# A change to a kernel

A Trainium2 kernel in raw Bass. Each change is traced through the code before it is run; then its result is given, and at the end why.

## The inputs

From the reference program:

~~~python
kernel_name = 'mk_sandwich_d1_jaxref_r8_9dc564'
~~~

The reference program's inputs, by name, type and shape:

~~~text
L0_attn_x: float32 [8, 256, 128]
L0_attn_W_qkv: float32 [128, 384]
L0_attn_b_qkv: float32 [384]
L0_attn_W_out: float32 [128, 128]
L0_attn_b_out: float32 [128]
L0_attn_rel_bias: float32 [257, 16]
L0_ffn_w1_w: float32 [512, 128]
L0_ffn_w1_s: float32 [512]
L0_ffn_w2_w: float32 [512, 128]
L0_ffn_w2_s: float32 [512]
L0_ffn_h1_w: float32 [512, 512]
L0_ffn_h1_s: float32 [512]
L0_ffn_h2_w: float32 [512, 512]
L0_ffn_h2_s: float32 [512]
L0_ffn_w3_w: float32 [128, 512]
L0_ffn_w3_s: float32 [128]
~~~

## The kernel

This version passes the check below. Parts that the changes do not touch are left out, as marked.

~~~python
import concourse.bass as bass
from concourse import mybir
# ... lines 3 to 8 stand in the diff
H, DK = 16, 8
HID = 512
P = 128
EPS = 1e-5
TOK = B * S
NT = TOK // P
TPB = S // P
MAX_REL = 128
REL = 2 * MAX_REL + 1
WIN = P + S
EXT = WIN + P - 1
CH = 512
NCH = TOK // CH
TPC = CH // P
NK = HID // P
PAIRS = H // 2
GROUPS = H // 4
HALF = H // 2
PARTS = 4
KROWS = PARTS * DK
# ... lines 29 to 34 stand in the diff
    n = ap.shape[-1]
    return bass.AP(tensor=ap.tensor, offset=ap.offset + n - 1, ap=[list(ap.ap[0]), [-1, n]])
def reverse_rows(ap):
    (row, m), (_, n) = ap.ap[1], ap.ap[2]
    return bass.AP(tensor=ap.tensor, offset=ap.offset + n - 1, ap=[list(ap.ap[0]), [row, m], [-1, n]])
def build(nc, x, wq, wk, wv, bq, bk, bv, wo, bo, ext, ext_max, w1, s1, w2, s2, h1, h1s, h2, h2s, w3, w3s,
          ident_in, out):
    ctx = ExitStack()
    with ctx:
        def sb(name, shape, dt=F32):
            return ctx.enter_context(nc.sbuf_tensor(name, shape, dt))
        def sem(name):
            return ctx.enter_context(nc.semaphore(name))
        ident = sb("ident", [P, P])
        identr = sb("identr", [P, P], F32R)
        wq_sb = sb("wq_sb", [P, D])
        wk_sb = sb("wk_sb", [P, D])
        wv_sb = sb("wv_sb", [P, D])
        wo_sb = sb("wo_sb", [P, D])
# ... lines 54 to 60 stand in the diff
        rstd = sb("rstd", [P, TPC])
# ... lines 62 to 77 stand in the diff
        ring = sb("ring", [P, PRING * 4 * S])
        probs = ring[:, :].rearrange("p (a k j n) -> p a k j n", a=PRING, k=2, j=2)
        bias_raw = ring[:, 0:2 * 4 * WIN].rearrange("p (a h c) -> p a h c", a=2, h=4)
        oT = big[:, H * WIN:H * WIN + 2 * GROUPS * S].rearrange(
            "p (a g n) -> p a g n", a=2, g=GROUPS)
        qk_f = big[:, H * WIN:H * WIN + 2 * CH].rearrange("p (a n) -> p a n", a=2)
# ... lines 84 to 102 stand in the diff
        misc = ctx.enter_context(nc.psum_tensor("misc", [P, 512], F32))
        bank = [st[0][:, 0, :], st[0][:, 1, :], st[1][:, 0, :], st[1][:, 1, :],
                ms[0][:, :, :].rearrange("p a n -> p (a n)"), ms[1][:, :, :].rearrange("p a n -> p (a n)"),
                pv[:, :], misc[:, :]]
        HBANK = ((0, 1, 2, 3), (4, 5, 6, 3))
        q_dram = nc.dram_tensor("q_parts", (2, P, TOK), F32, kind="Internal").ap()
        k_dram = nc.dram_tensor("k_parts", (2, P, TOK), F32, kind="Internal").ap()
        x_in = sem("x_in")
# ... lines 111 to 117 stand in the diff
        bias_hi_set = sem("bias_hi_set")
        bias_lo_set = sem("bias_lo_set")
        dve_order = sem("dve_order")
        var_set = sem("var_set")
# ... lines 122 to 136 left out
        ms_read = sem("ms_read")
        mT_ready = sem("mT_ready")
        mrow_set = sem("mrow_set")
        st_ready = sem("st_ready")
        exp_done = sem("exp_done")
        pv_ready = sem("pv_ready")
        oT_set = sem("oT_set")
# ... lines 144 to 147 left out
        y_ready = sem("y_ready")
        y_read = sem("y_read")
        y_norm = sem("y_norm")
        x1_set = sem("x1_set")
# ... lines 152 to 179 stand in the diff
            for c in range(NCH):
                sp.dma_start(xs[:, c * TPC:(c + 1) * TPC, :], xv[:, c * TPC:(c + 1) * TPC, :]).then_inc(x_in, 16)
# ... lines 182 to 189 stand in the diff
            for g in range(4):
                if g >= 2:
                    sp.wait_ge(bias_hi_set, g - 1)
                    sp.wait_ge(bias_lo_set, g - 1)
                sp.dma_start(bias_raw[:, g % 2, :, :],
                             bass.AP(tensor=ext.tensor, offset=4 * g * EXT,
                                     ap=[[1, P], [EXT, 4], [1, WIN]])).then_inc(raw_in[g % 2], 16)
                if g == 1:
                    with sp.Fori(0, NCH) as c:
                        tok = bass.ds(c * CH, CH)
                        sp.wait_ge(qk_hi_set, c * 2 + 2)
                        sp.dma_start(q_dram[0, :, tok], qk_hi[:, 0, :].bitcast(F32)).then_inc(parts_out, 16)
                        sp.dma_start(k_dram[0, :, tok], qk_hi[:, 1, :].bitcast(F32)).then_inc(parts_out, 16)
                        sp.wait_ge(qk_lo_set, c * 2 + 2)
                        sp.dma_start(q_dram[1, :, tok], qk_lo[:, 0, :].bitcast(F32)).then_inc(parts_out, 16)
                        sp.dma_start(k_dram[1, :, tok], qk_lo[:, 1, :].bitcast(F32)).then_inc(parts_out, 16)
                    sp.wait_ge(parts_out, NCH * PARTS_OUT)
                    sp.wait_ge(const_set, 4)
            def load_rows(b, par, half):
                for c in range(PARTS):
                    r = 2 * 32 * half + DK * c
                    for rows, dram, part in ((q_rows, q_dram, c // 2), (k_rows, k_dram, c % 2)):
                        src = dram[part, 64 * half:64 * (half + 1), bass.ds(b * S, S)]
                        sp.dma_start(rows[r:r + DK, par, :, :].bitcast(F32),
                                     src.rearrange("(t d) n -> d t n", d=DK)).then_inc(rows_in[half][par], 16)
            def load_mrow(b, par, half):
                sp.wait_ge(mrow_set, b * 2 + 1 + half)
                r = 64 * half + KROWS
                sp.dma_start(q_rows[r:r + 1, par, :, :].bitcast(F32), mrow[:, half, :].bitcast(F32)).then_inc(mrow_in[half], 16)
# ... lines 219 to 222 left out
            def batch(b, par, more=True, ahead=True):
                load_mrow(b, par, 1)
                if ahead:
                    sp.wait_ge(st_ready, b * PAIRS + PAIRS // 2)
                    load_rows(b + 2, par, 0)
                if more:
                    load_mrow(b + 1, 1 - par, 0)
                if ahead:
                    sp.wait_ge(st_ready, b * PAIRS + PAIRS)
                    load_rows(b + 2, par, 1)
            with sp.Fori(0, (B - 2) // 2) as i:
                batch(i * 2, 0)
                batch(i * 2 + 1, 1)
# ... lines 236 to 245 stand in the diff
            sp.wait_ge(out_done, NCH * 16)
        @block.gpsimd
        def _(pool):
            nc.gpsimd.memset(mhalf[:, :], -0.5).then_inc(const_set, 1)
            pool.wait_ge(const_set, 1)
            nc.gpsimd.memset(vx[:, :, :, DK:VC], 1.0).then_inc(const_set, 1)
            for n, r in ((2, KROWS), (3, 64 + KROWS)):
                pool.wait_ge(const_set, n)
                nc.gpsimd.memset(k_rows[r:r + 1, :, :, :].bitcast(F32), 1.0).then_inc(const_set, 1)
            def inv_std(n, width):
                pool.wait_ge(var_set, n)
                nc.gpsimd.tensor_tensor(rstd[:, 0:width], mv[:, 0:width, 1], mhalf[:, 0:width],
                                        ALU.pow).then_inc(rstd_set, 1)
            pool.wait_ge(const_set, 4)
            with pool.Fori(0, NCH) as c:
                inv_std(c + 1, TPC)
            for g in range(4):
                pool.wait_ge(bias_hi_set, g + 1)
                nc.gpsimd.tensor_tensor(bias_lo[:, 4 * g:4 * g + 4, :], reverse_rows(bias_raw[:, g % 2, :, :]),
                                        bias_hi[:, 4 * g:4 * g + 4, :].bitcast(F32),
                                        ALU.subtract).then_inc(bias_lo_set, 1)
            pool.wait_ge(v_set, NCH)
            def keep_near(b, par):
                nc.gpsimd.tensor_copy(v_near[:, par, :, :, :],
                                      vx[:, bass.ds(b * TPB, TPB), :, :]).then_inc(v_near_set, 1)
            keep_near(0, 0)
            keep_near(1, 1)
            def batch(b, par):
                pool.wait_ge(pv_ready, b * GROUPS + GROUPS)
                keep_near(b + 2, par)
                inv_std(b * 2 + NCH + 1, TPB)
                inv_std(b * 2 + NCH + 2, TPB)
            with pool.Fori(0, (B - 2) // 2) as i:
                batch(i * 2, 0)
                batch(i * 2 + 1, 1)
# ... lines 281 to 286 stand in the diff
        def _(dve):
            nc.vector.memset(pv[:, :], 0.0).then_inc(psum_zeroed, 1)
            dve.wait_ge(qkv_w_in, 160)
            nc.vector.tensor_copy(identr[:, :], ident[:, :]).then_inc(identr_set, 1)
            held = [0]
            def hold(semaphore, value):
                dve.wait_ge(semaphore, value)
                if not isinstance(value, int):
                    held[0] += 1
                    nc.vector.memset(pad[0:1, held[0] % PADS:held[0] % PADS + 1], 0.0)
            def moments(src, tiles, base):
                for t in range(tiles):
                    last = nc.vector.bn_stats(stats[:, t, :], src(t))
                last.then_inc(dve_order, 1)
                hold(dve_order, base + 1)
                for t in range(tiles):
                    last = nc.vector.bn_aggr(mv[:, t, :], stats[:, t, :])
                last.then_inc(dve_order, 1)
                dve.wait_ge(dve_order, base + 2)
                nc.vector.tensor_scalar(mv[:, 0:tiles, 1], mv[:, 0:tiles, 1], EPS, None, ALU.add).then_inc(var_set, 1)
            def normalize(dst, src, t):
                return nc.vector.tensor_scalar(dst, src, mv[:, t, 0:1], rstd[:, t:t + 1], ALU.subtract, ALU.mult)
            scale = float(1.0 / DK ** 0.5)
            dve.wait_ge(x_in, NCH * 16)
            dve.wait_ge(const_set, 4)
            def chunk(c, first=False):
# ... lines 313 to 317 left out
                for t in range(TPC):
                    last = normalize(xn[:, t, :], tile(t), t)
# ... lines 320 to 342 left out
            def maxima(b, s):
                for it in range(TPB):
                    hold(ms_ready, b * (2 * PAIRS) + (2 * s + it + 1))
                    for k in range(2):
                        h = 2 * s + k
                        col = P - it * P
                        last = nc.vector.tensor_tensor_reduce(
# ... lines 350 to 353 left out
            def weigh(b, it):
                dve.wait_ge(o_ready, b * TPB + it + 1)
# ... lines 356 to 359 left out
                nc.vector.tensor_tensor(
                    on[:, it, :].rearrange("p (h d) -> p h d", h=H), heads[:, :, 0:DK],
                    rsum[:, :].rearrange("p (h o) -> p h o", o=1).broadcast_to((P, H, DK)),
                    ALU.mult).then_inc(on_set, 1)
            def attn_moments(b):
                dve.wait_ge(y_ready, b + 1)
                nc.vector.tensor_tensor(y[:, :, :], misc[:, 0:TPB * D].rearrange("p (t d) -> p t d", t=TPB),
                                        bo_bc[:, :].rearrange("p (o d) -> p o d", o=1).broadcast_to((P, TPB, D)),
                                        ALU.add).then_inc(y_read, 1)
                hold(y_read, b + 1)
                moments(lambda t: y[:, t, :], TPB, b * 6 + base + 2)
            def residual(b, tile):
                dve.wait_ge(rstd_set, b * 2 + NCH + 1)
                for t in range(TPB):
                    last = normalize(y[:, t, :], y[:, t, :], t)
                last.then_inc(y_norm, 1)
                dve.wait_ge(y_norm, b + 1)
                xb = xs[:, bass.ds(b * TPB, TPB), :] if not isinstance(b, int) else xs[:, TPB * b:TPB * b + TPB, :]
                nc.vector.tensor_tensor(xb, xb, y[:, :, :], ALU.add).then_inc(x1_set, 1)
                hold(x1_set, b + 1)
                moments(lambda t: xs[:, bass.ds(b * TPB + t, 1), :].rearrange("p o d -> p (o d)"), TPB,
                        b * 6 + base + 4)
            def second_norm(b):
                dve.wait_ge(rstd_set, b * 2 + NCH + 2)
                if not (isinstance(b, int) and b == 0):
                    dve.wait_ge(zT_ready, b)
# ... lines 386 to 395 stand in the diff
                        if s == 5:
# ... lines 397 to 432 stand in the diff
                    last = normalize(xn[:, t, :], xn[:, t, :], t)
                last.then_inc(y3_norm, 1)
# ... lines 435 to 443 stand in the diff
                act.wait_ge(xnT_ready, c + 1)
                if not first:
                    act.wait_ge(v_ready, c)
                nc.scalar.copy(xT[:, :], bank[0]).then_inc(xT_set, 1)
                if not first:
                    act.wait_ge(parts_out, c * PARTS_OUT)
                for i in range(2):
                    act.wait_ge(qk_f_set, c * 2 + (i + 1))
                    nc.scalar.copy(qk_hi[:, i, :], qk_f[:, i, :]).then_inc(qk_hi_set, 1)
            chunk(0, first=True)
            with act.Fori(1, NCH) as c:
                chunk(c)
            for g in range(4):
                act.wait_ge(raw_in[g % 2], 16 * (g // 2 + 1))
                nc.scalar.copy(bias_hi[:, 4 * g:4 * g + 4, :], reverse_rows(bias_raw[:, g % 2, :, :])).then_inc(bias_hi_set, 1)
            def minus_max(b, half):
# ... lines 460 to 462 left out
                nc.scalar.mul(mrow[:, half, :], misc[0:HALF, 0:S], -1.0).then_inc(mrow_set, 1)
            def probabilities(b, s, first=False):
                act.wait_ge(st_ready, b * PAIRS + (s + 1))
                if not (first and s < PRING):
                    act.wait_ge(pv_ready, b * GROUPS + ((s - PRING) // 2 + 1))
                nc.scalar.activation(probs[:, s % PRING, :, :, :].rearrange("p k j n -> p (k j n)"),
                                     st[s % 2][:, :, :].rearrange("p k n -> p (k n)"), ACT.Exp).then_inc(exp_done, 1)
            def keep_weighted(b, par, g):
                act.wait_ge(pv_ready, b * GROUPS + (g + 1))
                nc.scalar.copy(oT[:, par, g, :], pv[:, 0:S]).then_inc(oT_set, 1)
            def keep_onT(b):
                act.wait_ge(onT_ready, b + 1)
# ... lines 475 to 481 stand in the diff
                    if s == 1:
                        minus_max(b, 1)
                    if s == 4 and not first:
# ... lines 485 to 497 stand in the diff
                batch(i * 2 + 2, 0)
            batch(B - 1, 1, more=False)
# ... lines 500 to 522 stand in the diff
            pe.wait_ge(qkv_w_in, 160)
            def chunk(c, first=False):
                pe.wait_ge(xn_set, c + 1)
                if not first:
                    pe.wait_ge(xT_set, c)
                for t in range(TPC):
                    last = nc.tensor.transpose(bank[0][:, t * P:(t + 1) * P], xn[:, t, :], ident[:, :])
                last.then_inc(xnT_ready, 1)
# ... lines 531 to 533 left out
                mm(bank[1], wq_sb[:, :], xT[:, :], start=True, stop=True).then_inc(q_ready, 1)
                mm(bank[2], wk_sb[:, :], xT[:, :], start=True, stop=True).then_inc(k_ready, 1)
                if not first:
                    pe.wait_ge(v_set, c)
                for t in range(TPC):
                    last = mm(bank[3][:, t * P:(t + 1) * P], xT[:, t * P:(t + 1) * P], wv_sb[:, :],
                              start=True, stop=True)
                last.then_inc(v_ready, 1)
# ... lines 542 to 547 left out
            def max_scores(b, par, s, first=False):
                if s % (PAIRS // 2) == 0:
                    pe.wait_ge(rows_in[s // (PAIRS // 2)][par], b * (ROW_DMAS * 8) + ROW_DMAS * (16 - 8 * par))
                for it in range(TPB):
                    if not (first and s == 0):
                        pe.wait_ge(ms_read, b * (2 * PAIRS) + (2 * s + it - 1))
                    for k in range(2):
                        h = 2 * s + k
                        last = mm(ms[it][:, k, :], rows(q_rows, par, h, 0)[:, it * P:(it + 1) * P],
                                  rows(k_rows, par, h, 0), start=True, stop=True)
                    last.then_inc(ms_ready, 1)
            def maxima_T(b, half):
                pe.wait_ge(ms_read, b * (2 * PAIRS) + PAIRS * (half + 1))
                for it in range(TPB):
                    last = mm(misc[0:HALF, it * P:(it + 1) * P], mx[:, it, half * HALF:(half + 1) * HALF],
                              ident[:, :], start=True, stop=True)
                last.then_inc(mT_ready, 1)
            def scores(b, par, s, first=False):
# ... lines 566 to 569 left out
                for k in range(2):
# ... lines 571 to 574 left out
                    for j, jt in enumerate((1, 0)):
                        last = mm(o[:, j * S:(j + 1) * S], rows(k_rows, par, h, 1)[:, jt * P:(jt + 1) * P],
                                  rows(q_rows, par, h, 1), start=False, stop=(j == 1))
                last.then_inc(st_ready, 1)
            def weighted(b, par, g, first=False):
# ... lines 580 to 584 left out
                for j, jt in enumerate((1, 0)):
                    for r in range(4):
                        h = 4 * g + r
                        last = mm(pv[32 * r:32 * r + VC, 0:S], v_near[:, par, jt, h, :],
                                  probs[:, (2 * g + r // 2) % PRING, r % 2, j, :], start=(j == 0), stop=(j == 1))
                last.then_inc(pv_ready, 1)
            def back(b, par, it):
# ... lines 592 to 595 left out
                for g in range(GROUPS):
                    last = nc.tensor.transpose(misc[:, g * P:(g + 1) * P], oT[:, par, g, it * P:(it + 1) * P],
                                               ident[:, :])
                last.then_inc(o_ready, 1)
            def heads_T(b):
                pe.wait_ge(on_set, b * TPB + TPB)
                for it in range(TPB):
                    last = nc.tensor.transpose(misc[:, it * P:(it + 1) * P], on[:, it, :], ident[:, :])
                last.then_inc(onT_ready, 1)
            def project(b):
                pe.wait_ge(onT_set, b + 1)
                for it in range(TPB):
                    last = mm(misc[:, it * P:(it + 1) * P], onT[:, it * P:(it + 1) * P], wo_sb[:, :],
                              start=True, stop=True)
                last.then_inc(y_ready, 1)
            def norm_T(b):
                pe.wait_ge(z_set, b + 1)
                for it in range(TPB):
                    last = nc.tensor.transpose(misc[:, it * P:(it + 1) * P], z[:, it, :], ident[:, :])
                last.then_inc(zT_ready, 1)
            pe.wait_ge(qk_f_set, 2 * NCH)
            pe.wait_ge(v_set, NCH)
            for s in range(PAIRS):
# ... lines 619 to 622 left out
            pe.wait_ge(bias_lo_set, 4)
            pe.wait_ge(psum_zeroed, 1)
            def batch(b, par, first=False, more=True):
                for s in range(PAIRS):
# ... lines 627 to 637 stand in the diff
                    if s >= 2 and s % 2 == 0:
                        weighted(b, par, s // 2 - 1, first)
                    if s == 1 and not first:
                        pe.wait_ge(mrow_set, b * 2 + 2)
                        back(b - 1, 1 - par, 0)
                    if s == 2 and not first:
                        back(b - 1, 1 - par, 1)
                    if s == 3 and not first:
                        heads_T(b - 1)
                    if s == 4 and not first:
                        project(b - 1)
                    if s == 5 and more:
                        if first:
                            pe.wait_ge(mrow_set, 2)
# ... lines 652 to 693 stand in the diff
                            pe.wait_ge(a1_set, c * NK + (k - NK + 1))
# ... lines 695 to 731 stand in the diff
    import concourse.bacc as bacc
    from concourse.bass_utils import run_bass_kernel_spmd
    a = {k.removeprefix("L0_"): np.asarray(v) for k, v in inputs.items()}
    w = a["attn_W_qkv"]
    bqkv = a["attn_b_qkv"]
    rel = np.ascontiguousarray(a["attn_rel_bias"].T)
# ... lines 738 to 744 stand in the diff
        "bq": col(bqkv[0:D]), "bk": col(bqkv[D:2 * D]), "bv": bqkv[None, 2 * D:3 * D],
# ... lines 746 to 754 stand in the diff
    nc = bacc.Bacc("TRN2", target_bir_lowering=False, num_devices=1)
    args = [nc.dram_tensor(k, v.shape, mybir.dt.from_np(v.dtype), kind="ExternalInput").ap() for k, v in arrays.items()]
    out = nc.dram_tensor("out", (TOK, D), F32, kind="ExternalOutput").ap()
    build(nc, *args, out)
    r = run_bass_kernel_spmd(nc, [arrays], core_ids=[0])
    return r.results[0]["out"].reshape(B, S, D)
~~~

## The check

Each version is built for the chip and then run in the instruction-level simulator with its race detector on. The run must end, and the outputs must be finite and agree with the reference within bounds. A version can fail by a data race, a semaphore race, a deadlock, NaN or inf, wrong values, a read of memory that it has not written, or a refusal by the build. The simulator fills memory that was never written with NaN and refuses most reads of bytes that still belong to an earlier tile.

## Change 1, to the kernel above

~~~diff
--- before.py
+++ after.py
@@ -3,6 +3,8 @@
 from contextlib import ExitStack
 F32 = mybir.dt.float32
 F32R = mybir.dt.float32r
+I32 = mybir.dt.int32
+AX = mybir.AxisListType
 ALU = mybir.AluOpType
 ACT = mybir.ActivationFunctionType
 B, S, D = 8, 256, 128
@@ -29,6 +31,9 @@
 VC = DK + 1
 PADS = 128
 PRING = 4
+W1, W2, W_H1, W_H2, W3 = 0, HID, 2 * HID, 2 * HID + NK * HID, 2 * HID + 2 * NK * HID
+WCOLS = W3 + NK * D
+WPIECE = 512
 def windows(ap, start, step, count, width):
     return bass.AP(tensor=ap.tensor, offset=ap.offset + start, ap=[list(ap.ap[0]), [step, count], [1, width]])
 def reverse(ap):
@@ -54,7 +59,6 @@
         bq_sb = sb("bq_sb", [P, 2])
         bv_bc = sb("bv_bc", [P, D])
         bo_bc = sb("bo_bc", [P, D])
-        w3s_bc = sb("w3s_bc", [P, D])
         xs = sb("xs", [P, NT, D])
         stats = sb("stats", [P, TPC, 6])
         mv = sb("mv", [P, TPC, 2])
@@ -62,16 +66,23 @@
         mhalf = sb("mhalf", [P, TPC])
         xn = sb("xn", [P, TPC, D])
         xT = sb("xT", [P, CH])
-        qk_hi = sb("qk_hi", [P, 2, CH], F32R)
-        qk_lo = sb("qk_lo", [P, 2, CH], F32R)
-        q_rows = sb("q_rows", [P, 2, HALF, S], F32R)
-        k_rows = sb("k_rows", [P, 2, HALF, S], F32R)
+        z_parts = sb("z_parts", [P, 2, TOK], F32R)
+        qk_hi = z_parts[:, 0, 0:2 * CH].rearrange("p (i n) -> p i n", i=2)
+        qk_lo = z_parts[:, 1, 0:2 * CH].rearrange("p (i n) -> p i n", i=2)
+        room = sb("room", [P, 2 * H * WIN + 4 * HALF * S], F32R)
+        bias_hi = room[:, 0:H * WIN].rearrange("p (h c) -> p h c", h=H)
+        bias_lo = room[:, H * WIN:2 * H * WIN].rearrange("p (h c) -> p h c", h=H)
+        rows_at = 2 * H * WIN
+        q_rows = room[:, rows_at:rows_at + 2 * HALF * S].rearrange(
+            "p (a h n) -> p a h n", a=2, h=HALF)
+        k_rows = room[:, rows_at + 2 * HALF * S:rows_at + 4 * HALF * S].rearrange(
+            "p (a h n) -> p a h n", a=2, h=HALF)
+        g_parts = room[:, 0:2 * NK * TOK].rearrange("p (a k n) -> p a k n", a=2, k=NK)
+        a1_parts = room[:, 2 * NK * TOK:2 * NK * (TOK + CH)].rearrange("p (a k n) -> p a k n", a=2, k=NK)
         vx = sb("vx", [P, NT, H, VC])
         v_near = sb("v_near", [P, 2, TPB, H, VC])
         big = sb("big", [P, NK * TOK])
         bias_max = big[:, 0:H * WIN].rearrange("p (h c) -> p h c", h=H)
-        bias_hi = sb("bias_hi", [P, H, WIN], F32R)
-        bias_lo = sb("bias_lo", [P, H, WIN], F32R)
         pad = sb("pad", [P, PADS])
         mx = sb("mx", [P, TPB, H])
         mrow = sb("mrow", [HALF, 2, S], F32R)
@@ -84,19 +95,19 @@
         rsum = sb("rsum", [P, H])
         on = sb("on", [P, TPB, D])
         onT = sb("onT", [P, S])
-        y = sb("y", [P, TPB, D])
-        z = sb("z", [P, TPB, D])
-        zT = sb("zT", [P, TOK])
-        w1_sb = sb("w1_sb", [P, HID])
-        w2_sb = sb("w2_sb", [P, HID])
-        h1_sb = sb("h1_sb", [P, NK, HID])
-        h2_sb = sb("h2_sb", [P, NK, HID])
-        w3_sb = sb("w3_sb", [P, NK, D])
+        y_and_z = sb("y_and_z", [P, 2 * TPB * D])
+        y = y_and_z[:, 0:TPB * D].rearrange("p (t d) -> p t d", t=TPB)
+        z = y_and_z[:, TPB * D:2 * TPB * D].rearrange("p (t d) -> p t d", t=TPB)
+        w_hi = sb("w_hi", [P, WCOLS], F32R)
+        w_lo = big[:, 0:WCOLS]
+        w_low_max = sb("w_low_max", [P, WCOLS // WPIECE])
+        w_low_top = sb("w_low_top", [P, 1])
+        w_low_any = sb("w_low_any", [1, 1])
         hs = sb("hs", [P, 4, NK])
-        g0 = big[:, :].rearrange("p (k n) -> p k n", k=NK)
-        a1 = ring[:, 0:NK * CH].rearrange("p (k n) -> p k n", k=NK)
-        a2 = ring[:, NK * CH:2 * NK * CH].rearrange("p (k n) -> p k n", k=NK)
+        w3s_sb = sb("w3s_sb", [P, 1])
+        act_f = ring[:, 0:2 * NK * CH].rearrange("p (a k n) -> p a k n", a=2, k=NK)
         gate = sb("gate", [P, 2, CH])
+        y3T = y_and_z[:, 0:CH]
         st = [ctx.enter_context(nc.psum_tensor(f"st{i}", [P, 2, 2 * S], F32)) for i in range(2)]
         ms = [ctx.enter_context(nc.psum_tensor(f"ms{i}", [P, 2, S], F32)) for i in range(2)]
         pv = ctx.enter_context(nc.psum_tensor("pv", [P, 512], F32))
@@ -111,7 +122,8 @@
         qkv_w_in = sem("qkv_w_in")
         max_bias_in = sem("max_bias_in")
         raw_in = [sem(f"raw_in{i}") for i in range(2)]
-        ffn_w_in = sem("ffn_w_in")
+        scales_in = sem("scales_in")
+        ffn_w_in = [sem(f"ffn_w_in{i}") for i in range(5)]
         const_set = sem("const_set")
         psum_zeroed = sem("psum_zeroed")
         identr_set = sem("identr_set")
@@ -152,28 +164,47 @@
         v_near_set = sem("v_near_set")
         z_set = sem("z_set")
         zT_ready = sem("zT_ready")
-        zT_set = sem("zT_set")
+        z_hi_set = sem("z_hi_set")
+        z_lo_set = sem("z_lo_set")
+        w_hi_set = sem("w_hi_set")
+        w_lo_set = sem("w_lo_set")
+        w_low_max_set = sem("w_low_max_set")
+        w_low_top_set = sem("w_low_top_set")
+        w_low_row = sem("w_low_row")
+        w_low_any_set = sem("w_low_any_set")
         up_ready = sem("up_ready")
         silu_done = sem("silu_done")
-        g0_set = sem("g0_set")
+        gate_set = sem("gate_set")
+        g_hi_set = sem("g_hi_set")
+        g_lo_pool = sem("g_lo_pool")
+        g_lo_dve = sem("g_lo_dve")
         a1_ready = sem("a1_ready")
         a1_set = sem("a1_set")
+        a1_hi_set = sem("a1_hi_set")
+        a1_lo_set = sem("a1_lo_set")
         a2_ready = sem("a2_ready")
         a2_set = sem("a2_set")
+        a2_hi_set = sem("a2_hi_set")
+        a2_lo_set = sem("a2_lo_set")
         y3_ready = sem("y3_ready")
-        y3_read = sem("y3_read")
+        y3T_set = sem("y3T_set")
+        y3_back = sem("y3_back")
+        y3_set = sem("y3_set")
         y3_norm = sem("y3_norm")
         out_set = sem("out_set")
         out_done = sem("out_done")
         block = ctx.enter_context(nc.Block())
+        def layer_parts(c, i, k):
+            if i == 0:
+                return a1_parts[:, 0, k, :], a1_parts[:, 1, k, :]
+            tok = bass.ds(c * CH, CH)
+            return g_parts[:, 0, k, tok], g_parts[:, 1, k, tok]
         ROW_DMAS = 2 * PARTS
         PARTS_OUT = 4 * 16
-        def loop_batches(eng, batch):
-            batch(0, 0)
-            with eng.Fori(0, (B - 2) // 2) as i:
-                batch(i * 2 + 1, 1)
-                batch(i * 2 + 2, 0)
-            batch(B - 1, 1)
+        def matrix_of(piece):
+            return sum(piece * WPIECE >= at for at in (W2, W_H1, W_H2, W3))
+        WPIECES = WCOLS // WPIECE
+        PIECES_AT = ((), (0, 1), (), (2,), (3, 4), (5,), (6, 7), (8, 9, 10))
         @block.sync
         def _(sp):
             xv = x.rearrange("(t p) d -> p t d", p=P)
@@ -182,8 +213,7 @@
                 if c == 0:
                     for dst, src in ((ident, ident_in), (wq_sb, wq), (wk_sb, wk), (wv_sb, wv), (bq_sb[:, 0:1], bq),
                                      (bq_sb[:, 1:2], bk), (bv_bc, bv.broadcast_to((P, D))),
-                                     (wo_sb, wo), (bo_bc, bo.broadcast_to((P, D))),
-                                     (w3s_bc, w3s.broadcast_to((P, D)))):
+                                     (wo_sb, wo), (bo_bc, bo.broadcast_to((P, D))), (w3s_sb, w3s)):
                         sp.dma_start(dst[:, :], src).then_inc(qkv_w_in, 16)
             sp.dma_start(bias_max[:, :, :], bass.AP(tensor=ext_max.tensor, offset=0,
                                                     ap=[[1, P], [EXT, H], [1, WIN]])).then_inc(max_bias_in, 16)
@@ -236,10 +266,11 @@
             batch(B - 2, 0, ahead=False)
             batch(B - 1, 1, more=False, ahead=False)
             ov = out.rearrange("(t p) d -> p t d", p=P)
-            for dst, src in ((w1_sb[:, :], w1), (w2_sb[:, :], w2), (h1_sb[:, :, :], h1), (h2_sb[:, :, :], h2),
-                             (w3_sb[:, :, :], w3), (hs[:, 0, :], s1), (hs[:, 1, :], s2), (hs[:, 2, :], h1s),
-                             (hs[:, 3, :], h2s)):
-                sp.dma_start(dst, src).then_inc(ffn_w_in, 16)
+            for i, (dst, src) in enumerate(((hs[:, 0, :], s1), (hs[:, 1, :], s2), (hs[:, 2, :], h1s), (hs[:, 3, :], h2s))):
+                sp.dma_start(dst, src).then_inc(scales_in, 16)
+            sp.wait_ge(ms_read, B * 2 * PAIRS)
+            for i, (at, src) in enumerate(((W1, w1), (W2, w2), (W_H1, h1), (W_H2, h2), (W3, w3))):
+                sp.dma_start(w_lo[:, at:at + src.shape[-1]], src).then_inc(ffn_w_in[i], 16)
             with sp.Fori(0, NCH) as c:
                 sp.wait_ge(out_set, c + 1)
                 sp.dma_start(ov[:, bass.ds(c * TPC, TPC), :], xs[:, bass.ds(c * TPC, TPC), :]).then_inc(out_done, 16)
@@ -281,6 +312,12 @@
             for b in (B - 2, B - 1):
                 inv_std(b * 2 + NCH + 1, TPB)
                 inv_std(b * 2 + NCH + 2, TPB)
+            with pool.Fori(0, NCH) as c:
+                for k in range(0, NK, 2):
+                    pool.wait_ge(g_hi_set, c * NK + (k + 1))
+                    tok = bass.ds(c * CH, CH)
+                    nc.gpsimd.tensor_tensor(g_parts[:, 1, k, tok], act_f[:, 0, k, :],
+                                            g_parts[:, 0, k, tok].bitcast(F32), ALU.subtract).then_inc(g_lo_pool, 1)
             with pool.Fori(0, NCH) as c:
                 inv_std(c + NCH + 2 * B + 1, TPC)
         @block.vector
@@ -386,10 +423,26 @@
                 for t in range(TPB):
                     last = normalize(z[:, t, :], xs[:, bass.ds(b * TPB + t, 1), :].rearrange("p o d -> p (o d)"), t)
                 last.then_inc(z_set, 1)
+            def z_low(b):
+                dve.wait_ge(z_hi_set, b + 1)
+                tok = bass.ds(b * S, S)
+                nc.vector.tensor_tensor(z_parts[:, 1, tok], misc[:, 0:S], z_parts[:, 0, tok].bitcast(F32),
+                                        ALU.subtract).then_inc(z_lo_set, 1)
+            def weights_low(piece):
+                cols = slice(piece * WPIECE, (piece + 1) * WPIECE)
+                dve.wait_ge(w_hi_set, piece + 1)
+                nc.vector.tensor_tensor(w_lo[:, cols], w_lo[:, cols], w_hi[:, cols].bitcast(F32),
+                                        ALU.subtract).then_inc(w_lo_set, 1)
+                dve.wait_ge(w_lo_set, piece + 1)
+                nc.vector.tensor_reduce(w_low_max[:, piece:piece + 1], w_lo[:, cols], AX.X, ALU.max,
+                                        apply_absolute_value=True).then_inc(w_low_max_set, 1)
             for s in range(PAIRS):
                 maxima(0, s)
             def batch(b, par, post=True, more=True):
                 for s in range(PAIRS):
+                    if not more:
+                        for piece in PIECES_AT[s]:
+                            weights_low(piece)
                     if post:
                         if s in (2, 3):
                             weigh(b - 1, s - 2)
@@ -397,36 +450,59 @@
                             attn_moments(b - 1)
                         if s == 6:
                             residual(b - 1, None)
-                        if s == 7:
-                            second_norm(b - 1)
                     if more:
                         maxima(b + 1, s)
+                    if post and s == 6:
+                        second_norm(b - 1)
+                    if post and s == 7:
+                        z_low(b - 1)
             batch(0, 0, post=False)
             with dve.Fori(0, (B - 2) // 2) as i:
                 batch(i * 2 + 1, 1)
                 batch(i * 2 + 2, 0)
             batch(B - 1, 1, more=False)
+            dve.wait_ge(w_low_max_set, WPIECES)
+            nc.vector.tensor_reduce(w_low_top[:, :], w_low_max[:, :], AX.X, ALU.max).then_inc(w_low_top_set, 1)
             weigh(B - 1, 0)
             weigh(B - 1, 1)
             attn_moments(B - 1)
             residual(B - 1, None)
             second_norm(B - 1)
-            dve.wait_ge(ffn_w_in, 144)
-            with dve.Fori(0, NCH) as c:
+            z_low(B - 1)
+            dve.wait_ge(w_low_row, 1)
+            nc.vector.tensor_reduce(w_low_any[:, :], bank[0][0:1, 0:P], AX.X, ALU.max).then_inc(w_low_any_set, 1)
+            dve.wait_ge(scales_in, 64)
+            def gates(c, first=False):
+                def low(k):
+                    dve.wait_ge(g_hi_set, c * NK + (k + 1))
+                    tok = bass.ds(c * CH, CH)
+                    nc.vector.tensor_tensor(g_parts[:, 1, k, tok], act_f[:, 0, k, :],
+                                            g_parts[:, 0, k, tok].bitcast(F32), ALU.subtract).then_inc(g_lo_dve, 1)
                 for k in range(NK):
                     dve.wait_ge(silu_done, c * NK + (k + 1))
+                    if not first:
+                        if k % 2 == 0:
+                            dve.wait_ge(g_lo_pool, c * (NK // 2) + (k // 2 - NK // 2 + 1))
+                        else:
+                            hold(g_lo_dve, c * (NK // 2) + (k // 2 - NK // 2 + 1))
                     nc.vector.scalar_tensor_tensor(
-                        out=g0[:, k, bass.ds(c * CH, CH)], in0=bank[2 * k + 1], scalar=hs[:, 1, k:k + 1],
-                        in1=gate[:, k % 2, :], op0=ALU.mult, op1=ALU.mult).then_inc(g0_set, 1)
+                        out=act_f[:, 0, k, :], in0=bank[2 * k + 1], scalar=hs[:, 1, k:k + 1],
+                        in1=gate[:, k % 2, :], op0=ALU.mult, op1=ALU.mult).then_inc(gate_set, 1)
+                    if k == 2:
+                        low(1)
+                low(3)
+            gates(0, first=True)
+            with dve.Fori(1, NCH) as c:
+                gates(c)
             base3 = base + 6 * B
-            def last_norm(c, first=False):
-                if not first:
-                    dve.wait_ge(out_set, c)
-                dve.wait_ge(y3_ready, c + 1)
-                nc.vector.tensor_tensor(xn[:, :, :], bank[7].rearrange("p (t d) -> p t d", t=TPC),
-                                        w3s_bc[:, :].rearrange("p (o d) -> p o d", o=1).broadcast_to((P, TPC, D)),
-                                        ALU.mult).then_inc(y3_read, 1)
-                hold(y3_read, c + 1)
+            def layer_low(c, i):
+                for k in range(NK):
+                    dve.wait_ge((a1_hi_set, a2_hi_set)[i], c * NK + (k + 1))
+                    hi, lo = layer_parts(c, i, k)
+                    nc.vector.tensor_tensor(lo, act_f[:, i, k, :], hi.bitcast(F32),
+                                            ALU.subtract).then_inc((a1_lo_set, a2_lo_set)[i], 1)
+            def last_norm(c):
+                dve.wait_ge(y3_set, c + 1)
                 moments(lambda t: xn[:, t, :], TPC, c * 2 + base3)
                 dve.wait_ge(rstd_set, c + (NCH + 2 * B + 1))
                 for t in range(TPC):
@@ -435,9 +511,13 @@
                 dve.wait_ge(y3_norm, c + 1)
                 xc = xs[:, bass.ds(c * TPC, TPC), :]
                 nc.vector.tensor_tensor(xc, xc, xn[:, :, :], ALU.add).then_inc(out_set, 1)
-            last_norm(0, first=True)
+            layer_low(0, 0)
+            layer_low(0, 1)
             with dve.Fori(1, NCH) as c:
-                last_norm(c)
+                layer_low(c, 0)
+                layer_low(c, 1)
+                last_norm(c - 1)
+            last_norm(NCH - 1)
         @block.scalar
         def _(act):
             def chunk(c, first=False):
@@ -475,7 +555,11 @@
                 nc.scalar.copy(onT[:, :], misc[:, 0:S]).then_inc(onT_set, 1)
             def keep_zT(b):
                 act.wait_ge(zT_ready, b + 1)
-                nc.scalar.copy(zT[:, bass.ds(b * S, S)], misc[:, 0:S]).then_inc(zT_set, 1)
+                nc.scalar.copy(z_parts[:, 0, bass.ds(b * S, S)], misc[:, 0:S]).then_inc(z_hi_set, 1)
+            def weights_high(piece):
+                act.wait_ge(ffn_w_in[matrix_of(piece)], 16)
+                cols = slice(piece * WPIECE, (piece + 1) * WPIECE)
+                nc.scalar.copy(w_hi[:, cols], w_lo[:, cols]).then_inc(w_hi_set, 1)
             minus_max(0, 0)
             def batch(b, par, first=False, more=True):
                 for s in range(PAIRS):
@@ -485,13 +569,16 @@
                         keep_onT(b - 1)
                     if s == 6 and more:
                         minus_max(b + 1, 0)
+                    if not more:
+                        for piece in PIECES_AT[s]:
+                            weights_high(piece)
+                    if s == 7 and not first:
+                        keep_zT(b - 1)
                     probabilities(b, s, first)
                     if s == 0 and not first:
                         keep_weighted(b - 1, 1 - par, GROUPS - 1)
                     if s >= 2 and s % 2 == 0:
                         keep_weighted(b, par, s // 2 - 1)
-                if not first:
-                    keep_zT(b - 1)
             batch(0, 0, first=True)
             with act.Fori(0, (B - 2) // 2) as i:
                 batch(i * 2 + 1, 1)
@@ -500,23 +587,57 @@
             keep_weighted(B - 1, 1, GROUPS - 1)
             keep_onT(B - 1)
             keep_zT(B - 1)
-            act.wait_ge(ffn_w_in, 144)
+            act.wait_ge(scales_in, 64)
             def gates(c, first=False):
+                def high(k):
+                    act.wait_ge(gate_set, c * NK + (k + 1))
+                    nc.scalar.copy(g_parts[:, 0, k, bass.ds(c * CH, CH)], act_f[:, 0, k, :]).then_inc(g_hi_set, 1)
                 for k in range(NK):
                     act.wait_ge(up_ready, c * NK + (k + 1))
                     if not (first and k < 2):
-                        act.wait_ge(g0_set, c * NK + (k - 1))
+                        act.wait_ge(gate_set, c * NK + (k - 1))
                     nc.scalar.activation(gate[:, k % 2, :], bank[2 * k], ACT.Silu,
                                          scale=hs[:, 0, k:k + 1]).then_inc(silu_done, 1)
+                    if k > 0:
+                        high(k - 1)
+                high(NK - 1)
             gates(0, first=True)
             with act.Fori(1, NCH) as c:
                 gates(c)
-            with act.Fori(0, NCH) as c:
-                for i, (ready, dst, done) in enumerate(((a1_ready, a1, a1_set), (a2_ready, a2, a2_set))):
-                    for k in range(NK):
-                        act.wait_ge(ready, c * NK + (k + 1))
-                        nc.scalar.activation(dst[:, k, :], bank[HBANK[i][k]], ACT.Gelu,
-                                             scale=hs[:, 2 + i, k:k + 1]).then_inc(done, 1)
+            def layer(c, i, first=False):
+                ready, done, hi_set, lo_set = ((a1_ready, a1_set, a1_hi_set, a1_lo_set),
+                                               (a2_ready, a2_set, a2_hi_set, a2_lo_set))[i]
+                for k in range(NK):
+                    act.wait_ge(ready, c * NK + (k + 1))
+                    if not first:
+                        act.wait_ge(lo_set, c * NK + (k - NK + 1))
+                    nc.scalar.activation(act_f[:, i, k, :], bank[HBANK[i][k]], ACT.Gelu,
+                                         scale=hs[:, 2 + i, k:k + 1]).then_inc(done, 1)
+                    act.wait_ge(done, c * NK + (k + 1))
+                    nc.scalar.copy(layer_parts(c, i, k)[0], act_f[:, i, k, :]).then_inc(hi_set, 1)
+            def keep_y3T(c):
+                act.wait_ge(y3_ready, c + 1)
+                nc.scalar.mul(y3T[:, :], bank[7], w3s_sb[:, 0:1]).then_inc(y3T_set, 1)
+            def keep_y3(c, first=False):
+                act.wait_ge(y3_back, c + 1)
+                if not first:
+                    act.wait_ge(out_set, c)
+                nc.scalar.copy(xn[:, :, :].rearrange("p t d -> p (t d)"), bank[7]).then_inc(y3_set, 1)
+            act.wait_ge(g_lo_pool, NCH * NK // 2)
+            act.wait_ge(g_lo_dve, NCH * NK // 2)
+            layer(0, 0, first=True)
+            layer(0, 1, first=True)
+            layer(1, 0)
+            keep_y3T(0)
+            layer(1, 1)
+            keep_y3(0, first=True)
+            with act.Fori(2, NCH) as c:
+                layer(c, 0)
+                keep_y3T(c - 1)
+                layer(c, 1)
+                keep_y3(c - 1)
+            keep_y3T(NCH - 1)
+            keep_y3(NCH - 1)
         @block.tensor
         def _(pe):
             mm = nc.tensor.matmul
@@ -627,11 +748,19 @@
                     if more:
                         max_scores(b + 1, 1 - par, s)
                     if s == 1:
+                        if not more:
+                            pe.wait_ge(z_lo_set, b - 1)
                         if first:
                             pe.wait_ge(mrow_set, 1)
                         else:
                             pe.wait_ge(oT_set, b * GROUPS)
                         maxima_T(b, 1)
+                    if s == 7 and not first:
+                        if more:
+                            pe.wait_ge(mrow_set, b * 2 + 3)
+                        else:
+                            pe.wait_ge(y_read, b)
+                        norm_T(b - 1)
                     scores(b, par, s, first)
                     if s == 0 and not first:
                         weighted(b - 1, 1 - par, GROUPS - 1)
@@ -652,42 +781,41 @@
                         else:
                             pe.wait_ge(y_read, b)
                         maxima_T(b + 1, 0)
-                    if s == 7 and not first:
-                        if more:
-                            pe.wait_ge(mrow_set, b * 2 + 3)
-                        else:
-                            pe.wait_ge(y_read, b)
-                        norm_T(b - 1)
             batch(0, 0, first=True)
             with pe.Fori(0, (B - 2) // 2) as i:
                 batch(i * 2 + 1, 1)
                 batch(i * 2 + 2, 0)
             batch(B - 1, 1, more=False)
             weighted(B - 1, 1, GROUPS - 1)
-            pe.wait_ge(zT_set, B - 1)
+            pe.wait_ge(z_lo_set, B - 1)
             back(B - 1, 1, 0)
             back(B - 1, 1, 1)
             heads_T(B - 1)
             project(B - 1)
             pe.wait_ge(y_read, B)
             norm_T(B - 1)
-            pe.wait_ge(ffn_w_in, 144)
+            pe.wait_ge(w_low_top_set, 1)
             pe.wait_ge(exp_done, B * PAIRS)
-            pe.wait_ge(ms_read, B * 2 * PAIRS)
-            pe.wait_ge(oT_set, B * GROUPS)
-            pe.wait_ge(zT_set, B)
-            def gates(c, first=False):
+            mm(bank[0][0:1, 0:P], w_low_top[:, :], ident[:, :], start=True, stop=True).then_inc(w_low_row, 1)
+            def product(o, weight, x, exact, first=True, last=True):
+                hi, lo = x
+                w = w_hi[:, weight]
+                mm(o, w, hi, start=first, stop=False)
+                done = mm(o, w, lo, start=False, stop=last and exact)
+                if not exact:
+                    mm(o, w_lo[:, weight], hi.bitcast(F32), start=False, stop=False)
+                    done = mm(o, w_lo[:, weight], lo.bitcast(F32), start=False, stop=last)
+                return done
+            def columns(at, j, k, width):
+                return slice(at + j * width + k * P, at + j * width + (k + 1) * P)
+            def gates(c, exact, first=False):
+                zc = [z_parts[:, a, bass.ds(c * CH, CH)] for a in range(2)]
                 for k in range(NK):
                     if not first:
-                        pe.wait_ge(g0_set, c * NK + (k - NK + 1))
-                    zc = zT[:, bass.ds(c * CH, CH)]
-                    mm(bank[2 * k], w1_sb[:, k * P:(k + 1) * P], zc, start=True, stop=True)
-                    mm(bank[2 * k + 1], w2_sb[:, k * P:(k + 1) * P], zc, start=True, stop=True).then_inc(up_ready, 1)
-            gates(0, first=True)
-            with pe.Fori(1, NCH) as c:
-                gates(c)
-            pe.wait_ge(g0_set, NCH * NK)
-            def layer1(c, first=False):
+                        pe.wait_ge(gate_set, c * NK + (k - NK + 1))
+                    product(bank[2 * k], columns(W1, 0, k, HID), zc, exact)
+                    product(bank[2 * k + 1], columns(W2, 0, k, HID), zc, exact).then_inc(up_ready, 1)
+            def layer1(c, exact, first=False):
                 for k in range(NK):
                     if not first:
                         if k < 3:
@@ -695,37 +823,64 @@
                         else:
                             pe.wait_ge(a2_set, c * NK)
                     for j in range(NK):
-                        last = mm(bank[HBANK[0][k]], h1_sb[:, j, k * P:(k + 1) * P], g0[:, j, bass.ds(c * CH, CH)],
-                                  start=(j == 0), stop=(j == NK - 1))
+                        last = product(bank[HBANK[0][k]], columns(W_H1, j, k, HID), layer_parts(c, 1, j), exact,
+                                       first=(j == 0), last=(j == NK - 1))
                     last.then_inc(a1_ready, 1)
-            def layer2(c, first=False):
-                pe.wait_ge(a1_set, c * NK + NK)
+            def layer2(c, exact, first=False):
                 for k in range(NK):
                     if not first and k < 3:
                         pe.wait_ge(a2_set, c * NK + (k - NK + 1))
                     for j in range(NK):
-                        last = mm(bank[HBANK[1][k]], h2_sb[:, j, k * P:(k + 1) * P], a1[:, j, :],
-                                  start=(j == 0), stop=(j == NK - 1))
+                        if k == 0:
+                            pe.wait_ge(a1_lo_set, c * NK + (j + 1))
+                        last = product(bank[HBANK[1][k]], columns(W_H2, j, k, HID), layer_parts(c, 0, j), exact,
+                                       first=(j == 0), last=(j == NK - 1))
                     last.then_inc(a2_ready, 1)
-            def layer3(c, first=False):
-                pe.wait_ge(a2_set, c * NK + NK)
+            def layer3(c, exact, first=False):
                 if not first:
-                    pe.wait_ge(y3_read, c)
+                    pe.wait_ge(y3_set, c)
+                for j in range(NK):
+                    pe.wait_ge(a2_lo_set, c * NK + (j + 1))
+                    last = product(bank[7], columns(W3, j, 0, D), layer_parts(c, 1, j), exact,
+                                       first=(j == 0), last=(j == NK - 1))
+                last.then_inc(y3_ready, 1)
+            def tokens_back(c):
+                pe.wait_ge(y3T_set, c + 1)
                 for t in range(TPC):
-                    for j in range(NK):
-                        last = mm(bank[7][:, t * P:(t + 1) * P], a2[:, j, t * P:(t + 1) * P], w3_sb[:, j, :],
-                                  start=(j == 0), stop=(j == NK - 1))
-                last.then_inc(y3_ready, 1)
-            layer1(0, first=True)
-            layer2(0, first=True)
-            layer1(1)
-            layer3(0, first=True)
-            layer2(1)
-            with pe.Fori(2, NCH) as c:
-                layer1(c)
-                layer3(c - 1)
-                layer2(c)
-            layer3(NCH - 1)
+                    last = nc.tensor.transpose(bank[7][:, t * P:(t + 1) * P], y3T[:, t * P:(t + 1) * P], ident[:, :])
+                last.then_inc(y3_back, 1)
+            def ffn(exact):
+                gates(0, exact, first=True)
+                with pe.Fori(1, NCH) as c:
+                    gates(c, exact)
+                pe.wait_ge(gate_set, NCH * NK)
+                pe.wait_ge(g_hi_set, NCH * NK)
+                pe.wait_ge(g_lo_pool, NCH * NK // 2)
+                pe.wait_ge(g_lo_dve, NCH * NK // 2)
+                layer1(0, exact, first=True)
+                layer2(0, exact, first=True)
+                layer1(1, exact)
+                layer3(0, exact, first=True)
+                layer2(1, exact)
+                tokens_back(0)
+                with pe.Fori(2, NCH) as c:
+                    layer1(c, exact)
+                    layer3(c - 1, exact)
+                    layer2(c, exact)
+                    tokens_back(c - 1)
+                layer3(NCH - 1, exact)
+                tokens_back(NCH - 1)
+            pe.wait_ge(w_hi_set, WPIECES)
+            pe.wait_ge(ms_read, B * 2 * PAIRS)
+            pe.wait_ge(oT_set, B * GROUPS)
+            pe.wait_ge(z_hi_set, B)
+            pe.wait_ge(z_lo_set, B)
+            pe.wait_ge(w_low_any_set, 1)
+            some_low = pe.value_load(w_low_any[0:1, 0:1].bitcast(I32))
+            with pe.If(some_low != 0):
+                ffn(exact=False)
+            with pe.Else():
+                ffn(exact=True)
     return nc
 def kernel(**inputs):
     import numpy as np
@@ -738,7 +893,7 @@
     pad = ((0, 0), (P - 1, EXT - REL - (P - 1)))
     col = lambda v: v.reshape(-1, 1)
     tiles = lambda v: v.reshape(NK, P).T
-    weights = lambda m, n: m.T.reshape(NK, P, n).transpose(1, 0, 2)
+    weights = lambda m: m.T.reshape(NK, P, -1).transpose(1, 0, 2).reshape(P, -1)
     arrays = {
         "x": a["attn_x"].reshape(TOK, D),
         "wq": w[:, 0:D], "wk": w[:, D:2 * D], "wv": w[:, 2 * D:3 * D],
@@ -746,9 +901,9 @@
         "wo": a["attn_W_out"], "bo": a["attn_b_out"][None, :],
         "ext": np.pad(rel, pad, mode="edge")[:, ::-1], "ext_max": np.pad(rel[:, ::-1], pad, mode="edge")[:, ::-1],
         "w1": a["ffn_w1_w"].T, "s1": tiles(a["ffn_w1_s"]), "w2": a["ffn_w2_w"].T, "s2": tiles(a["ffn_w2_s"]),
-        "h1": weights(a["ffn_h1_w"], HID), "h1s": tiles(a["ffn_h1_s"]),
-        "h2": weights(a["ffn_h2_w"], HID), "h2s": tiles(a["ffn_h2_s"]),
-        "w3": weights(a["ffn_w3_w"], D), "w3s": a["ffn_w3_s"][None, :],
+        "h1": weights(a["ffn_h1_w"]), "h1s": tiles(a["ffn_h1_s"]),
+        "h2": weights(a["ffn_h2_w"]), "h2s": tiles(a["ffn_h2_s"]),
+        "w3": weights(a["ffn_w3_w"]), "w3s": col(a["ffn_w3_s"]),
         "ident_in": np.eye(P, dtype=np.float32),
     }
     arrays = {k: np.ascontiguousarray(v) for k, v in arrays.items()}
~~~

### Trace

1. Hunks in diff order.
   - Constants: `WCOLS`, `WPIECE`.
   - SBUF: `z_parts` holds `qk_hi/qk_lo`. `room` holds bias, rows, then `g_parts/a1_parts`. `w_lo` lies on `big`, `act_f` on `ring`, `y3T` on `y_and_z`.
   - Semaphores are added; `layer_parts`, `matrix_of` and `PIECES_AT` are new.
   - SP: `w3s_sb`, scales, and weights gated on `ms_read`.
   - Pool: low parts for even k.
   - DVE: `z_low`, `weights_low`, `second_norm` moved, gates, `layer_low`, `last_norm`.
   - ACT: `weights_high`, `keep_zT` moved, highs, `keep_y3T`, `keep_y3`.
   - PE: `norm_T` moved, flag matmul, `product`, two branches.
   - Host: weight layouts.

2. Extents. TOK=2048, NCH=4, NK=4, WIN=384, HALF=8.
   - Bias pair is 2·16·384=12288 columns and rows 4·8·256=8192, so `room` has 20480. `g_parts` is 0..16384 and `a1_parts` runs to 8·2560=20480, an exact fit.
   - WCOLS=1024+4096+512=5632, below 6144 where `oT` starts in `big`.
   - `act_f` is 4096 columns, as is `ring` (4·4·256).
   - `w_hi` replaces 22528 bytes of weights with 22528. `z_parts` (16384) replaces `qk_hi`, `qk_lo` and `zT` (16384). `room` equals the four tensors it absorbs, and `w3s_bc` goes, so space does not grow.

3. Weights. `matrix_of`: piece 0→0, 1→1, 2..5→2, 6..9→3, 10→4. `PIECES_AT` lists 0..10 once, in order, so `w_hi_set >= piece+1` matches. Host column j·out+n agrees with `columns(at, j, k, width)`.
   - Can the DMA overwrite `bias_max` still in use? `sp.wait_ge(ms_read, B * 2 * PAIRS)` is 128, the last maxima increment.
   - `weights_low` subtracts in place only after ACT's copy raised `w_hi_set`.

4. Can the last batch hang on the weights? SP passes `load_mrow(7, 1)` once `mrow_set` is 16. ACT calls `minus_max(b, 1)` at s=1 ahead of that trip's `weights_high`. It needs PE's `maxima_T(7,1)`, which waits `z_lo_set` 6 and `oT_set` 28. The first comes from DVE batch 6 at s=7 (`z_low(5)`), the second from ACT at s=0. `ms_read` 128 is reached in DVE batch 6. At s=7 ACT copies pieces 8..10 before `keep_zT`, and DVE subtracts them before `z_low(6)`. No cycle.

5. Moved `norm_T`. In batch b at s=6 DVE does `residual`, `maxima(b+1,6)`, `second_norm(b-1)`. PE at s=7 issues `max_scores(b+1,7)`, which for b=6 waits `ms_read` 125 and 126; 126 is maxima(7,6), before `second_norm` on DVE. Then come `norm_T`, ACT's `keep_zT`, and DVE's `z_low` after maxima(b+1,7), whose scores are already issued. `misc` is free: `mrow_set` b·2+3 is `minus_max(b+1,0)`, the previous reader.

6. `misc` gains a DVE reader in `z_low`. Does PE overwrite it at the next s=1 with `maxima_T`? The printed wait `oT_set` covers only ACT. For b=3 with `more`, `max_scores(4,…,1)` precedes `maxima_T` and waits `ms_read` 64+2. That is maxima(4,0), issued by DVE after `z_low(1)` at the end of its batch 2. The PSUM page of the Trainium skill calls the VectorE queue strict FIFO, and the increment belongs to the later completed instruction, so `z_low` has finished. The last batch has no `max_scores` and instead carries `pe.wait_ge(z_lo_set, b - 1)`=6. After it, `z_lo_set` 7 precedes `back(7)`. Closed for both forms.

7. Flag. The matmul into `bank[0]` waits `exp_done` 64, so `st` is read. DVE reduces one row after `w_low_row`; PE loads the word after `w_low_any_set`. The maximum is of absolute values, so zero lows leave zero bits. PE gates start later still, with `oT_set`, `z_hi_set`, `z_lo_set` covering banks 6 and 7.

8. Gates. For c=1, `g_lo_pool` waits are 1 and 2, `g_lo_dve` 1 and 2; for c=3, 5 and 6. They are the previous chunk's low of the same k. DVE calls `low(1)` after k=2; ACT calls `high(1)` after silu k=2, which needs `up_ready` 4c+3 from PE and `gate_set` 4c+1, then waits 4c+2. No cycle. `g_parts` lands on bias and rows only after `up_ready`, hence after all PE score reads. Pool touches SBUF alone.

9. Layers. PE: L1(0), L2(0), L1(1), L3(0), L2(1), back(0), then L1(c), L3(c-1), L2(c), back(c-1). ACT: layer(0,0), (0,1), (1,0), y3T(0), (1,1), y3(0), and so on, the same order.
   - a2 overwrites `g_parts` chunk c only after `a2_ready`, behind L1(c) on PE.
   - `a1_parts` for c+1 follows L1(c+1), behind L2(c).
   - Bank 3 in L2 lost `a1_set` 4c+4; `a1_lo_set` 4c+4 at k=0, j=3 implies it.
   - Loop c=3: `keep_y3(2)` waits `out_set` 2, given by `last_norm(1)` in DVE trip 2. `layer3(2)` waits `y3_set` 2, from `keep_y3(1)` in ACT trip 2.
   - Final orientation: W3 stationary gives D on partitions, so the `[P,1]` scale is correct, and the transposes restore tokens. `y3T` is rewritten only after `y3_ready(c)`, behind back(c-1).

10. `last_norm` replaced `hold(y3_read, …)` by `dve.wait_ge(y3_set, c + 1)` right before `bn_stats`, while elsewhere a register-valued wait ahead of `bn_stats` goes through `hold` and its pad memset. Is data ordering lost? No: the writer is now ACT, and `y3_set` is raised by the copy itself. Whether the memset served an encoding need is not stated in the code; the Trainium skill does not say. Plain register waits precede other DVE ops here. This stays a residual risk.

11. `z_parts` over `qk_hi/qk_lo`: the first z write comes in batch 1. SP waited `parts_out` for all chunks before loading rows, and scores depend on those rows. Ordered.

12. Forecast. No printed line yields a race, hang or bad extent. The riskiest new access is `z_low`'s read of `misc`, closed by the `ms_read` wait in `max_scores` and by `z_lo_set` in the last batch. The dropped `hold` leaves some chance of a build refusal; a pass is the likelier result.

Verdict before the run: it passes the check (chance of passing: 64 in 100).

### Result

The version passed the check.

## Why change 1 passed

A near version failed with a data race:

~~~text
PsumBankConflict: PSUM bank conflict (core 0): Activation READ(misc) and the earlier PE WRITE(misc) both use PSUM bank 7, partitions 0-31, and nothing orders them: the earlier instruction is PE instruction #1209 and engine Activation is only synchronized with PE instructions through #1208.
Prior Instruction I-2991 :  PE Matmult wait:S[w_low_top_set]>=1 out=[dt.float32@misc_set+256:[[512, 1], [1, 128]]] in=[dt.float32@ident_set:[[128, 128], [1, 128]], dt.float32@w_low_top_set:[[1, 128], [1, 1]]] start_tensor_calc=True stop_tensor_calc=True tile_size=(128, 32) tile_position=(0, 0)  update:S[w_low_row]++1
[cut]
~~~

From that version to this one (the hunks that bear on the fault; 4 others are left out):

~~~diff
--- before.py
+++ after.py
@@ -471,5 +471,5 @@
             z_low(B - 1)
             dve.wait_ge(w_low_row, 1)
-            nc.vector.tensor_reduce(w_low_any[:, :], misc[0:1, S:S + P], AX.X, ALU.max).then_inc(w_low_any_set, 1)
+            nc.vector.tensor_reduce(w_low_any[:, :], bank[0][0:1, 0:P], AX.X, ALU.max).then_inc(w_low_any_set, 1)
             dve.wait_ge(scales_in, 64)
             def gates(c, first=False):
@@ -796,14 +796,15 @@
             norm_T(B - 1)
             pe.wait_ge(w_low_top_set, 1)
-            mm(misc[0:1, S:S + P], w_low_top[:, :], ident[:, :], start=True, stop=True).then_inc(w_low_row, 1)
-            def product(o, weight, x, j, exact):
+            pe.wait_ge(exp_done, B * PAIRS)
+            mm(bank[0][0:1, 0:P], w_low_top[:, :], ident[:, :], start=True, stop=True).then_inc(w_low_row, 1)
+            def product(o, weight, x, exact, first=True, last=True):
                 hi, lo = x
                 w = w_hi[:, weight]
-                mm(o, w, hi, start=(j == 0), stop=False)
-                last = mm(o, w, lo, start=False, stop=exact)
+                mm(o, w, hi, start=first, stop=False)
+                done = mm(o, w, lo, start=False, stop=last and exact)
                 if not exact:
                     mm(o, w_lo[:, weight], hi.bitcast(F32), start=False, stop=False)
-                    last = mm(o, w_lo[:, weight], lo.bitcast(F32), start=False, stop=True)
-                return last
+                    done = mm(o, w_lo[:, weight], lo.bitcast(F32), start=False, stop=last)
+                return done
             def columns(at, j, k, width):
                 return slice(at + j * width + k * P, at + j * width + (k + 1) * P)
@@ -868,5 +872,4 @@
                 tokens_back(NCH - 1)
             pe.wait_ge(w_hi_set, WPIECES)
-            pe.wait_ge(exp_done, B * PAIRS)
             pe.wait_ge(ms_read, B * 2 * PAIRS)
             pe.wait_ge(oT_set, B * GROUPS)
~~~

The easiest place to break is the one-row flag matmul, which needs a PSUM bank while ACT is still emptying the last results. In the near version it wrote `misc[0:1, S:S + P]` straight after `norm_T(B - 1)`, waiting only for `w_low_top_set`. ACT's read of `misc`, likely `keep_zT(B - 1)`, waits only for `zT_ready`, so it was ordered after #1208 (likely the last transpose) but not against #1209, the flag matmul.

The columns differ (the flag starts at +256, `keep_zT` reads `misc[:, 0:S]`), but that does not help. The message names bank 7, partitions 0-31, and the PSUM page of the Trainium skill says accesses by two engines to one bank and quadrant collide even at disjoint columns.

Here the matmul writes `bank[0][0:1, 0:P]`, part of `st[0]`, whose last reader is ACT's `probabilities`. The line `pe.wait_ge(exp_done, B * PAIRS)`, that is 64, now stands before the matmul; the near version had this line after it, ahead of the gates. DVE reads the row after `w_low_row`, and PE does not start the gates, which reuse bank 0, until `w_low_any_set`. So `misc` is left to ACT and `z_low` until the FFN, guarded by `z_hi_set` and `z_lo_set`.

On a chip. No chip run of this version is shown, and a pass in the simulator leaves that open.

The trace in hindsight. Step 7 decided it: it names `bank[0]`, the `exp_done` wait of 64, and the order `w_low_row`, reduce, `w_low_any_set`, load. Step 12 ranked `z_low`'s read of `misc` as the riskiest access; step 6 closes that read soundly (for b=3 the wait reaches 66, given by maxima(4,0), issued after z_low(1)), but the near run shows the flag matmul to be the tighter place.

The pass settles step 10's doubt for this build: the plain `dve.wait_ge(y3_set, c + 1)` before `bn_stats` was accepted, and no race was reported. Steps 3 to 6 rest partly on left-out lines of `maxima`, where the `ms_read` increments must stand, since no printed line raises that semaphore.

To carry over. When a change adds a small matmul into a PSUM bank, list every engine still reading or writing any part of that bank in the same quadrant, since other columns do not protect it, and check that the writer waits for the last of those accesses before the write itself, or is otherwise ordered against them.
